# A change to a kernel

A Trainium2 kernel in raw Bass. Each change is traced through the code before it is run; then its result is given, and at the end why.

## The inputs

From the reference program:

~~~python
kernel_name = 'mk_vit_tower_cls_d2_tok_img256_r4_fed615'
~~~

The reference program's inputs, by name, type and shape:

~~~text
x: float32 [8, 64, 128, 64]
cls_tok: float32 [1, 1, 64]
L0_tok_W: float32 [64, 1152]
L0_attn_W_Q: float32 [64, 64]
L0_attn_W_K: float32 [64, 64]
L0_attn_W_V: float32 [64, 64]
L0_ffn_gate_w: float32 [64, 16]
L0_ffn_gate_b: float32 [16]
L0_ffn_w1: float32 [16, 64, 128]
L0_ffn_b1: float32 [16, 128]
L0_ffn_w2: float32 [16, 128, 64]
L0_ffn_b2: float32 [16, 64]
L0_ffn_gamma: float32 [64]
L0_ffn_beta: float32 [64]
L1_attn_W_qkv: float32 [192, 64]
L1_attn_b_qkv: float32 [192]
L1_attn_kln_w: float32 [16, 1, 4]
L1_attn_kln_b: float32 [16, 1, 4]
L1_attn_vln_w: float32 [16, 1, 4]
L1_attn_vln_b: float32 [16, 1, 4]
L1_attn_W_proj: float32 [64, 64]
L1_attn_b_proj: float32 [64]
L1_ffn_Wq_pk: float32 [64, 512]
L1_ffn_pk_keys: float32 [2, 64, 8, 32]
L1_ffn_Wq: float32 [64, 512]
L1_ffn_keys_table: float32 [32768, 64]
L1_ffn_values_table: float32 [32768, 64]
L1_ffn_Wo: float32 [512, 64]
~~~

## The kernel

This version passes the check below. Parts that the changes do not touch are left out, as marked.

~~~python
from contextlib import ExitStack
import numpy as np
import concourse.bass as bass
import concourse.mybir as mybir
from concourse.alu_op_type import AluOpType as ALU
F32 = mybir.dt.float32
F16 = mybir.dt.float16
BF16 = mybir.dt.bfloat16
ACT = mybir.ActivationFunctionType
AX_X = mybir.AxisListType.X
B, C_IN, T_IN, V_IN = 8, 64, 128, 64
D = 64
# ... lines 13 to 15 left out
P = 114
NI = 9
PAD = NI * P
G = NI * B
# ... lines 20 to 23 left out
H = 8
NK = 64
TOPK = 16
C3 = 3 * P
NC = G // 3
# ... lines 29 to 62 left out
class Chain:
    def __init__(self, eng, sem):
        self.eng, self.sem, self.n = eng, sem, 0
# ... lines 66 to 74 left out
    def restart(self):
        self.join()
        self.eng.sem_clear(self.sem)
        self.n = 0
def wait_alone(eng, sem, value, passed):
    eng.wait_ge(sem, value)
    eng.sem_inc(passed, 1)
# ... lines 82 to 86 left out
    def sem(name):
        return ctx.enter_context(nc.semaphore(phase + "_" + name))
    return sb, ps, sem
def embed(nc, t, d):
    with ExitStack() as ctx:
        sb, ps, sem = pool_of(ctx, nc, "embed")
# ... lines 93 to 101 left out
        s_x = [sem("x_in0"), sem("x_in1")]
        s_o = [sem("out_stored0"), sem("out_stored1")]
        s_ps, s_sb, s_passed = sem("tok_ps"), sem("tok_sb"), sem("waits_passed")
# ... lines 105 to 108 left out
        def _(sp):
# ... lines 110 to 122 left out
            with sp.Fori(0, B // 2) as i:
                ready = [sp.snap(i * 4 + 1), sp.snap(i * 4 + 3)]
                for k in range(2):
                    wait_alone(sp, s_ps, ready[k], s_passed)
                    sp.dma_start(xt[:, k, :, :, :], xv[i, k]).then_inc(s_x[k], 16)
        @block.tensor
        def _(pe):
# ... lines 130 to 136 left out
            pe.sem_inc(s_ps, 3)
            with pe.Fori(0, B // 2) as i:
                for k in range(2):
                    pe.wait_ge(s_x[k], (i + 1) * 16)
                    for half in range(2):
                        pe.wait_ge(s_sb, i * 4 + (2 * k + half + 1))
                        for vt in range(4):
                            n0 = 2 * (4 * half + vt)
                            for q in range(PATCH // 2):
                                xq = xt[:, k, q % 4, n0 + q // 4:n0 + q // 4 + 2, :].rearrange("p m v -> p (m v)")
                                mm = nc.tensor.matmul(psE[:, half, vt * D:(vt + 1) * D], xq, gw[:, q, :],
# ... lines 148 to 150 left out
        def _(dve):
# ... lines 152 to 154 left out
            dve.sem_inc(s_sb, 2)
            with dve.Fori(0, B // 2) as i:
# ... lines 157 to 163 left out
        def _(act):
            for k in range(2):
                act.sem_inc(s_o[k], 32)
            with act.Fori(0, B // 2) as i:
                for k in range(2):
                    act.wait_ge(s_sb, i * 4 + (2 * k + 4))
                    for n2 in range(2):
                        act.dma_start(h0[i, k, 1:SEQ, :].rearrange("(v vt two) o -> two v vt o", vt=8, two=2)[n2],
# ... lines 172 to 178 left out
def layer0_and_kv(nc, t, d, kvs):
    with ExitStack() as ctx:
        sb, ps, sem = pool_of(ctx, nc, "layer0")
# ... lines 182 to 220 left out
        s_c, s_load, s_store, s_passed = sem("consts_in"), sem("tile_in"), sem("tile_stored"), sem("waits_passed")
# ... lines 222 to 233 left out
        def _(sp):
# ... lines 235 to 239 left out
            for dst, src in loads:
                sp.dma_start(dst[:, :], src).then_inc(s_c, 16)
            sp.dma_start(w1[:, :, :], t["w1"]).then_inc(s_c, 16)
            sp.dma_start(w2[:, :, :], t["w2"]).then_inc(s_c, 16)
            with sp.Fori(0, NI) as i:
# ... lines 245 to 249 left out
                wait_alone(sp, s_kv, nxt, s_passed)
                wait_alone(sp, s_q3, nxt, s_passed)
# ... lines 252 to 255 left out
                wait_alone(sp, s_store, stored, s_passed)
        @block.tensor
        def _(pe):
            def to_T(src, into, n=B):
                for b in range(n):
                    mm = pe.transpose(into[0:src.shape[2], b // 4, (b % 4) * P:(b % 4 + 1) * P], src[:, b, :], ident[0:P, 0:P])
                return mm
            pe.wait_ge(s_c, 16 * 19)
            with pe.Fori(0, NI) as i:
                nxt = i + 1
                wait_alone(pe, s_xn, nxt, s_passed)
# ... lines 267 to 272 left out
                wait_alone(pe, s_qk, nxt, s_passed)
# ... lines 274 to 289 left out
                wait_alone(pe, s_x2, nxt, s_passed)
# ... lines 291 to 295 left out
                wait_alone(pe, s_gates, nxt, s_passed)
# ... lines 297 to 320 left out
                wait_alone(pe, s_x3, nxt, s_passed)
# ... lines 322 to 333 left out
        def _(act):
            act.wait_ge(s_c, 16 * 19)
            with act.Fori(0, NI) as i:
# ... lines 337 to 339 left out
                def copy_T(src, dst, s, rows=D):
                    for u in range(2):
                        ins = act.copy(dst[0:rows, u, :], src[0:rows, u, 0:HALF])
# ... lines 343 to 380 left out
        def _(dve):
# ... lines 382 to 386 left out
            c.restart()
            dve.wait_ge(s_c, 16 * 19)
            with dve.Fori(0, NI) as i:
# ... lines 390 to 412 left out
                for u in range(2):
                    src = psQ[0:P, u, :].rearrange("p (a e) -> p a e", e=32)
                    c.send(v.tensor_tensor(ra[:, 8 * u:8 * u + 8, :, :].rearrange("p a w e -> p (a w) e"), src,
                                           rope[:, 0, :].unsqueeze(1).to_broadcast([P, 16, 32]), ALU.mult))
                    c.send(v.tensor_tensor(rb[:, 8 * u:8 * u + 8, :, :].rearrange("p a w e -> p (a w) e"), src,
# ... lines 418 to 490 left out
                wait_alone(dve, s_kv, nxt, s_passed)
                c.restart()
def linear_attention(nc, t, d, kvs):
    with ExitStack() as ctx:
        sb, ps, sem = pool_of(ctx, nc, "linear")
# ... lines 496 to 503 left out
        s_c, s_load, s_store, s_passed = sem("consts_in"), sem("tile_in"), sem("tile_stored"), sem("waits_passed")
# ... lines 505 to 509 left out
        def _(sp):
            for dst, src in ((ident, t["ident"]), (headmask, t["headmask"]), (wp, t["wp3"]),
                             (bp, t["bp3"].to_broadcast([P, D]))):
                sp.dma_start(dst[:, :], src).then_inc(s_c, 16)
            with sp.Fori(0, NI) as i:
# ... lines 515 to 518 left out
                wait_alone(sp, s_xT, i + 1, s_passed)
                sp.dma_start(d["h2"][i], hb[:, :, :]).then_inc(s_store, 16)
                sp.dma_start(d["x4T"][:, 0:G * P].rearrange("o (i u n) -> i o u n", i=NI, u=2)[i], xT[:, :, :]).then_inc(s_store, 16)
                wait_alone(sp, s_store, i * 32 + 32, s_passed)
            sp.dma_start(d["x4T"][:, G * P:G * P + C3], xT[:, 0, 0:C3]).then_inc(s_store, 16)
            sp.wait_ge(s_store, NI * 32 + 16)
        @block.tensor
        def _(pe):
            pe.wait_ge(s_c, 64)
            pe.wait_ge(s_kvm, 1)
            with pe.Fori(0, NI) as i:
                nxt = i + 1
                wait_alone(pe, s_load, i * 64 + 64, s_passed)
# ... lines 532 to 540 left out
                wait_alone(pe, s_xn, nxt, s_passed)
# ... lines 542 to 545 left out
        def _(act):
            with act.Fori(0, NI) as i:
# ... lines 548 to 557 left out
        def _(dve):
# ... lines 559 to 561 left out
            dve.wait_ge(s_c, 64)
            v.tensor_tensor(kvs[:, :, :], kvs[:, :, :], headmask[:, :].unsqueeze(1).to_broadcast([D, B, D]),
                            ALU.mult).then_inc(s_kvm, 1)
            with dve.Fori(0, NI) as i:
# ... lines 566 to 586 left out
                v.tensor_tensor(xn[:, :, :], xn[:, :, :], std.unsqueeze(2).to_broadcast(full), ALU.mult).then_inc(s_xn, 1)
                c.restart()
KT = 32
LA = 4
UNITS_BEFORE = 16
UNITS = 32
FREE_AT = (2, 17, 22, 27)
def units_at(h, kt):
    if h >= 1 and kt == 7:
        return [("kv", h - 1)]
    if h >= 1 and kt == 12:
        return [("keysT", h - 1)]
    if kt not in FREE_AT:
        return []
    k = FREE_AT.index(kt)
    if h == 1:
        return [("query", k)]
    g = h // 6
    n = 4 * (h - (2, 6)[g]) + k
    if h in (2, 3, 6, 7) and n < 6:
        return [("score", n // 2, 2 * (n % 2) + g)]
    return []
FIRST_UNITS = [("query", k) for k in range(4)] + [("score", t, 2 * p + g) for g in range(2) for t in range(3) for p in range(2)]
LAST_UNITS = [("kv", H - 1), ("keysT", H - 1)]
STACK_AT = {4: 0, 9: 1, 14: 2}
ACT_BEHIND, DVE_BEHIND = 4, 3
PIECES = {1: "max0", 2: "max1", 4: "drop0", 5: "drop1", 7: "next0", 8: "next1", 10: "shift",
          12: "sums", 14: "smax", 15: "sdrop", 16: "snext", 18: "bound", 20: "parts", 27: "low", 29: "scale"}
def memory(nc, t, d, tab, s_tab):
    with ExitStack() as ctx:
        sb, ps, sem = pool_of(ctx, nc, "memory")
        ident, ident16 = sb("ident", [128, 128]), sb("ident16", [128, 128], F16)
        wqpk, pkeys = sb("wqpk", [D, 4, 128]), sb("pkeys", [128, 4, 4, NK])
        sel = sb("sel", [128, 2, 8, 128], F16)
        xT = sb("xT", [D, C3])
        qpk = sb("qpk", [128, 4, C3])
        sc = sb("sc", [P, 3, 2, H, NK])
        t16, tr = sb("t16", [P, 3, 2, TOPK]), sb("tr", [P, 3, 2, TOPK])
        tmp = sb("tmp", [P, 3, 2, NK])
        cand, ctmp = sb("cand", [P, 3, NCAND]), sb("ctmp", [P, 3, NCAND])
        c16, e16 = sb("c16", [P, 3, TOPK]), sb("e16", [P, 3, TOPK])
        thr = sb("thr", [P, 3, 3])
        rz = sb("rz", [P, 3])
        ab, lo32 = sb("ab", [P, 2, 3, NK]), sb("lo32", [P, 2, 3, NK])
        stk = sb("stk", [P, 2, 3, 5, 2, 32], F16)
        stack = sb("stack", [128, 2, 4, C3], F16)
        scale = sb("scale", [P, 4, 3])
        ew, ww = sb("ew", [128, 4, C3]), sb("ww", [128, 4, C3])
        kvT = sb("kvT", [128, C3])
        kvo = sb("kvo", [P, 2, 3, 2 * D])
        kT = sb("kT", [D, 2, C3])
        psS = ps("psS", [128, 4, 512])
        psKV = ps("psKV", [128, 2, 512])
        psT = ps("psT", [128, 4, 2, P], F16)
        psM = ps("psM", [128, 512])
        s_c, s_x, s_passed, s_id = sem("consts_in"), sem("chunk_in"), sem("waits_passed"), sem("ident16")
        s_sum, s_exp, s_weight = sem("sums"), sem("exps"), sem("weights")
        s_acc, s_kvT = sem("head_product"), sem("head_product_sb")
        s_unit, s_unit_used = sem("unit"), sem("unit_used")
        s_T, s_T_used = sem("stack_ps"), sem("stack_sb")
        s_sel_chain = sem("selection_chain")
        s_bound, s_ex, s_parts, s_hi, s_lo, s_stk = sem("bound"), sem("ex"), sem("parts"), sem("hi"), sem("lo"), sem("stk")
        s_kvo, s_kT = sem("kv_scaled"), sem("keysT_sb")
        s_stored = [sem("stored0"), sem("stored1")]
        block = ctx.enter_context(nc.Block())
        @block.sync
        def _(sp):
            sp.dma_start(ident[:, :], t["ident"]).then_inc(s_c, 16)
            sp.dma_start(wqpk[:, :, :], t["wqpk"].rearrange("d (k n) -> d k n", k=4)).then_inc(s_c, 16)
            sp.dma_start(sel[:, :, :, :], t["sel"].rearrange("r (o s m) -> r o s m", o=2, s=8)).then_inc(s_c, 16)
            sp.wait_ge(s_id, 1)
            for blk in range(4):
                for k in range(4):
                    sp.dma_start(pkeys[32 * k:32 * k + 32, blk, k, :],
                                 t["pkeys"][(4 * blk + k) * 32:(4 * blk + k + 1) * 32, :]).then_inc(s_c, 16)
            sp.dma_start(xT[:, :], d["x4T"][:, 0:C3]).then_inc(s_x, 16)
            for k in range(2):
                sp.sem_inc(s_stored[k], 32)
            sp.wait_ge(s_unit, 4)
            with sp.Fori(0, NC) as c:
# ... lines 667 to 674 stand in the diff
        @block.tensor
        def _(pe):
            def sums(c, n):
                h, kt = (n // KT) % H, n % KT
                v, q = kt // 8, kt % 8
                pe.matmul(psS[:, n % 4, 0:C3], sel[:, v % 2, q, :], stack[:, h % 2, v, :],
                          start=True, stop=True).then_inc(s_sum, 1)
            def unit(c, j, u):
                kind = u[0]
                pe.wait_ge(s_unit_used, c * UNITS + (UNITS_BEFORE + j) if not (type(c) is int) else UNITS_BEFORE + j)
                if kind == "query":
                    if type(c) is int:
                        pe.wait_ge(s_x, 16)
                    else:
                        pe.wait_ge(s_x, c * 16 + 32)
                    mm = pe.matmul(psM[:, 0:C3], wqpk[:, u[1], :], xT[:, :], start=True, stop=True)
                elif kind == "score":
                    _, ti, blk = u
                    mm = pe.matmul(psM[0:P, 0:4 * NK], qpk[:, blk, ti * P:(ti + 1) * P],
                                   pkeys[:, blk, :, :].rearrange("r k n -> r (k n)"), start=True, stop=True)
                elif kind == "kv":
                    wait_alone(pe, s_kvT, c * H + (u[1] + 1 + 2), s_passed)
                    for ti in range(3):
                        mm = pe.transpose(psM[0:P, ti * 128:(ti + 1) * 128], kvT[:, ti * P:(ti + 1) * P], ident[:, :])
                else:
                    wait_alone(pe, s_kvo, c * H + (u[1] + 1), s_passed)
                    for ti in range(3):
                        mm = pe.transpose(psM[0:D, ti * P:(ti + 1) * P], kvo[:, u[1] % 2, ti, 0:D], ident[0:P, 0:P])
                mm.then_inc(s_unit, 1)
            def turn(c, h, ti):
                one = type(c) is int
                if ti == 0:
                    if one:
                        pe.wait_ge(s_stk, h + 1)
                    else:
                        wait_alone(pe, s_stk, c * H + (h + 1), s_passed)
                if one:
                    if ti:
                        pe.wait_ge(s_T_used, 3 * h + ti)
                else:
                    wait_alone(pe, s_T_used, c * (3 * H) + (3 * h + ti), s_passed)
                for v in range(4):
                    mm = pe.transpose(psT[:, v, 0, :], stk[:, h % 2, ti, v:v + 2, :, :].rearrange("p v w e -> p (v w e)"),
                                      ident16[0:P, 0:P])
                mm.then_inc(s_T, 1)
            pe.wait_ge(s_c, 16 * 19)
            for j, u in enumerate(FIRST_UNITS):
                unit(0, j - UNITS_BEFORE, u)
            pe.wait_ge(s_id, 2)
            for ti in range(3):
                turn(0, 0, ti)
            pe.wait_ge(s_T_used, 3)
            for n in range(LA):
                sums(0, n)
            pe.wait_ge(s_tab, 16 * H)
            with pe.Fori(0, NC) as c:
                j = 0
                for h in range(H):
                    for kt in range(KT):
                        n = h * KT + kt
                        if kt == 0:
                            pe.wait_ge(s_kvT, c * H + (h + 1))
                        pe.wait_ge(s_weight, c * (H * KT) + (n + 1))
                        mm = pe.matmul(psKV[:, h % 2, 0:C3], tab[h][:, kt, :], ww[:, n % 4, :],
                                       start=(kt == 0), stop=(kt == KT - 1))
                        if kt == KT - 1:
                            mm.then_inc(s_acc, 1)
                        if kt == KT - LA:
                            pe.wait_ge(s_T_used, c * (3 * H) + 3 * (h + 2))
                        sums(c, n + LA)
                        for u in units_at(h, kt):
                            unit(c, j, u)
                            j += 1
                        if kt in STACK_AT:
                            turn(c, h + 1, STACK_AT[kt])
                for u in LAST_UNITS:
                    unit(c, j, u)
                    j += 1
                assert j == UNITS
        @block.scalar
        def _(act):
            def unit(c, j, u):
                kind = u[0]
                one = type(c) is int
                if kind == "kv":
                    return
                act.wait_ge(s_unit, UNITS_BEFORE + j + 1 if one else c * UNITS + (UNITS_BEFORE + j + 1))
                if kind == "query":
                    act.copy(qpk[:, u[1], :], psM[:, 0:C3]).then_inc(s_unit_used, 1)
                elif kind == "score":
# ... lines 765 to 770 left out
                else:
                    h = u[1]
                    act.wait_ge(s_stored[h % 2], c * (16 * H) + 32 * (h // 2 + 1))
                    act.copy(kT[:, h % 2, :], psM[0:D, 0:C3]).then_inc(s_kT, 1)
                    act.wait_ge(s_kT, c * H + (h + 1))
                    act.sem_inc(s_unit_used, 1)
# ... lines 777 to 790 left out
            def low(c, s):
# ... lines 792 to 794 left out
                src = ab[:, 0, :, 0:32]
                act.copy(stk[:, s % 2, :, 4, 0, :], src)
                act.mul(stk[:, s % 2, :, 4, 1, :], lo32[:, 0, :, 0:32], 2048.0).then_inc(s_stk, 1)
            act.sem_inc(s_kvT, 2)
# ... lines 799 to 806 left out
            with act.Fori(0, NC) as c:
                j = 0
                for h in range(H):
                    for kt in range(KT):
                        n = h * KT + kt
                        act.wait_ge(s_sum, c * (H * KT) + (n + 1))
                        act.activation(ew[:, n % 4, :], psS[:, n % 4, 0:C3], ACT.Exp).then_inc(s_exp, 1)
                        if h and kt == ACT_BEHIND + 1:
                            act.wait_ge(s_acc, c * H + h)
                            act.copy(kvT[:, :], psKV[:, (h - 1) % 2, 0:C3]).then_inc(s_kvT, 1)
                        for u in units_at(h, kt - ACT_BEHIND):
                            unit(c, j, u)
                            j += 1
                        if kt - ACT_BEHIND in STACK_AT:
                            from_turn(c, h + 1, STACK_AT[kt - ACT_BEHIND])
                        if kt == 23:
                            roots(c, h + 2)
                        if kt == 25:
                            high(c, h + 2)
                        if kt == 30:
                            low(c, h + 2)
                act.wait_ge(s_acc, c * H + H)
                act.copy(kvT[:, :], psKV[:, 1, 0:C3]).then_inc(s_kvT, 1)
# ... lines 830 to 833 left out
        def _(dve):
# ... lines 835 to 838 left out
            def piece(c, s, what):
                h = s % H
                one = type(c) is int
                rows = [(ti, w) for ti in range(3) for w in range(2)]
                ch.join()
                if what == "max0" and not one:
                    if s >= H:
                        wait_alone(dve, s_unit_used, c * UNITS + (UNITS_BEFORE + SCORES_A), s_passed)
                    elif s == 4:
                        wait_alone(dve, s_unit_used, c * UNITS + (UNITS_BEFORE + SCORES_B - UNITS), s_passed)
                if what in ("max0", "max1"):
                    for ti, w in rows[3 * int(what[-1]):][:3]:
                        ch.send(v.max(t16[:, ti, w, 0:8], sc[:, ti, w, h, :]))
                elif what in ("drop0", "drop1"):
                    for ti, w in rows[3 * int(what[-1]):][:3]:
                        ch.send(v.match_replace(tmp[:, ti, w, :], t16[:, ti, w, 0:8], sc[:, ti, w, h, :], -3.0e38))
                elif what in ("next0", "next1"):
                    for ti, w in rows[3 * int(what[-1]):][:3]:
                        ch.send(v.max(t16[:, ti, w, 8:16], tmp[:, ti, w, :]))
                elif what == "shift":
                    if not one:
                        wait_alone(dve, s_stk, c * H + s, s_passed)
                    elif s:
# ... lines 862 to 866 left out
                elif what == "sums":
# ... lines 868 to 870 left out
                        ch.send(v.tensor_tensor(dst, tr[:, :, 0, a:a + na].unsqueeze(3).to_broadcast([P, 3, na, nb]),
                                                tr[:, :, 1, 0:nb].unsqueeze(2).to_broadcast([P, 3, na, nb]), ALU.add))
                        o += na * nb
                elif what == "smax":
                    for ti in range(3):
                        ch.send(v.max(c16[:, ti, 0:8], cand[:, ti, :]))
                elif what == "sdrop":
                    for ti in range(3):
                        ch.send(v.match_replace(ctmp[:, ti, :], c16[:, ti, 0:8], cand[:, ti, :], -3.0e38))
                elif what == "snext":
                    for ti in range(3):
                        ch.send(v.max(c16[:, ti, 8:16], ctmp[:, ti, :]))
                elif what == "bound":
                    ch(v.tensor_scalar(thr[:, 0, :], c16[:, :, TOPK - 1], 1.0 + 2.0 ** -20, -(2.0 ** -16), ALU.mult, ALU.add))
                    ch(v.tensor_scalar(thr[:, 0, :], thr[:, 0, :], -87.0, None, ALU.max))
                    v.tensor_scalar(thr[:, 1, :], thr[:, 0, :], SHIFT, None, ALU.add).then_inc(s_bound, 1)
                    if one:
                        dve.wait_ge(s_bound, at(c, s))
                    else:
                        wait_alone(dve, s_bound, at(c, s), s_passed)
                elif what == "parts":
                    ch(v.tensor_tensor(ab[:, 0, :, :], ab[:, 0, :, :], thr[:, 1, :].unsqueeze(2).to_broadcast([P, 3, NK]), ALU.subtract))
                    if not one:
                        wait_alone(dve, s_T, c * (3 * H) + 3 * (s - 1), s_passed)
                    v.tensor_scalar(ab[:, :, :, :], ab[:, :, :, :], -30000.0, None, ALU.max).then_inc(s_parts, 1)
                elif what == "low":
                    if one:
                        dve.wait_ge(s_hi, at(c, s))
                    else:
                        wait_alone(dve, s_hi, at(c, s), s_passed)
                    for w in range(2):
                        ins = v.tensor_tensor(lo32[:, w, :, :].rearrange("p t (u e) -> p t u e", u=2),
                                              ab[:, w, :, :].rearrange("p t (u e) -> p t u e", u=2),
                                              stk[:, s % 2, :, w:w + 3:2, 0, :], ALU.subtract)
                    ins.then_inc(s_lo, 1)
                elif what == "scale":
                    if one:
                        dve.wait_ge(s_ex, at(c, s))
                    else:
                        wait_alone(dve, s_ex, at(c, s), s_passed)
                    ch(v.tensor_reduce(rz[:, :], e16[:, :, :], AX_X, ALU.add))
                    ch(v.reciprocal(rz[:, :], rz[:, :]))
                    ch.send(v.tensor_tensor(scale[:, s % 4, :], thr[:, 2, :], rz[:, :], ALU.mult))
            def unit(c, j, u):
                if u[0] != "kv":
                    return
                h = u[1]
                ch.join()
                dve.wait_ge(s_stored[h % 2], c * (16 * H) + 32 * (h // 2 + 1))
                dve.wait_ge(s_unit, c * UNITS + (UNITS_BEFORE + j + 1))
                v.tensor_tensor(kvo[:, h % 2, :, :], psM[0:P, 0:3 * 128].rearrange("p (t n) -> p t n", t=3),
                                scale[:, h % 4, :].unsqueeze(2).to_broadcast([P, 3, 128]), ALU.mult).then_inc(s_kvo, 1)
                dve.wait_ge(s_kvo, c * H + (h + 1))
                dve.sem_inc(s_unit_used, 1)
            v.memset(pkeys[:, :, :, :], 0.0).then_inc(s_id, 1)
            dve.wait_ge(s_c, 16 * 19)
            v.tensor_copy(ident16[:, :], ident[:, :]).then_inc(s_id, 1)
            dve.wait_ge(s_unit_used, UNITS_BEFORE)
            for s in range(2):
                for what in PIECES.values():
                    piece(0, s, what)
            ch.restart()
            with dve.Fori(0, NC) as c:
                j = 0
                for h in range(H):
                    for kt in range(KT):
                        n = h * KT + kt
                        dve.wait_ge(s_exp, c * (H * KT) + (n + 1))
                        v.scalar_tensor_tensor(ww[:, n % 4, :], psS[:, n % 4, 0:C3], -SHIFT, ew[:, n % 4, :],
                                               ALU.is_ge, ALU.mult).then_inc(s_weight, 1)
                        for u in units_at(h, kt - DVE_BEHIND):
                            unit(c, j, u)
                            j += 1
                        if kt in PIECES:
                            piece(c, h + 2, PIECES[kt])
                for u in LAST_UNITS:
                    unit(c, j, u)
                    j += 1
                ch.restart()
NU = NI * (NI // 3 + 1) // 2
# ... lines 951 to 984 stand in the diff
        NB = 4
        ident, ident_b = sb("ident", [128, 128]), sb("ident_b", [128, 128], BF16)
        causal, causal_b = sb("causal", [P, 2, P]), sb("causal_b", [P, 2, P], BF16)
        xb = sb("xb", [D, PAD])
        wq, wo = sb("wq", [D, NB, D]), sb("wo", [D + 1, NB, D + 1])
        kA, qA = sb("kA", [D + 1, NB, PAD]), sb("qA", [D + 1, 2, PAD])
        vA = sb("vA", [P, NB, NI, D + 1])
        mx, m3 = sb("mx", [P, NI, NI // 3]), sb("m3", [P, NI])
        nm = sb("nm", [P, NI, D + 1])
        ex = sb("ex", [P, 3, C3])
        oT = sb("oT", [D + 1, 2, C3])
        rz, yh = sb("rz", [P, 3]), sb("yh", [P, 3, D])
        y = sb("y", [P, NI, D])
        psA, psB, psO = ps("psA", [128, 2, 512]), ps("psB", [128, 2, 512]), ps("psO", [128, 2, 512])
        psM, psY = ps("psM", [128, 512]), ps("psY", [128, 512])
        s_c, s_set, s_bf, s_passed = sem("consts_in"), sem("buffers_set"), sem("bf16_set"), sem("waits_passed")
        s_in = [sem(f"head_in{k}") for k in range(NB)]
        s_x, s_q, s_done = sem("x_in"), sem("queries_made"), sem("head_done")
        s_misc, s_misc_used = sem("misc"), sem("misc_used")
        s_row, s_row_used, s_neg = sem("row"), sem("row_used"), sem("maxima")
        s_col, s_exp, s_pv = sem("col"), sem("exps"), sem("pv")
# ... lines 1006 to 1012 stand in the diff
            sp.dma_start(ident[:, :], t["ident"]).then_inc(s_c, 16)
# ... lines 1014 to 1032 stand in the diff
            set_one = Chain(pool, s_set)
            set_one(v.memset(kA[D:D + 1, :, :], 1.0))
            set_one(v.memset(vA[:, :, :, :], 1.0))
            set_one(v.memset(nm[:, :, :], 0.0))
            set_one(v.memset(wo[:, :, :], 0.0))
            set_one(v.memset(wo[D:D + 1, :, D:D + 1], 1.0))
            with pool.Fori(0, B) as b:
                pool.dma_start(y[:, :, :], d["h2"].rearrange("i p b o -> b p i o")[b]).then_inc(s_yin, 16)
                wait_alone(pool, s_yd, b * N_3 + N_3, s_passed)
                pool.dma_start(out[b, 0:(NI - 1) * P, :].rearrange("(i p) o -> p i o", p=P), y[:, 0:NI - 1, :]).then_inc(s_stored, 16)
                pool.dma_start(out[b, (NI - 1) * P:SEQ, :], y[0:P - 1, NI - 1, :]).then_inc(s_stored, 16)
                wait_alone(pool, s_stored, b * 32 + 32, s_passed)
        @block.tensor
        def _(pe):
# ... lines 1047 to 1062 stand in the diff
                            pe.wait_ge(s_neg, b * N_3 + (3 * h + u + 1))
                            for ti in range(3):
                                mm = pe.matmul(psM[0:D + 1, ti * P:(ti + 1) * P], nm[:, 3 * u + ti, :], ident[0:P, 0:P],
                                               start=True, stop=True)
                        mm.then_inc(s_misc, 1)
# ... lines 1068 to 1074 stand in the diff
                        mm = pe.matmul(psA[0:P, n % 2, 0:cols], qA[0:D, k, i * P:(i + 1) * P],
                                       kA[0:D, w, kc * C3:kc * C3 + cols], start=True, stop=not diag)
                        if diag:
                            mm = pe.matmul(psA[0:P, n % 2, cols - P:cols], ident_b[0:P, 0:P], causal_b[:, 0, :],
                                           start=False, stop=True)
                        mm.then_inc(s_row, 1)
# ... lines 1081 to 1087 stand in the diff
                        diag = j >= 3 * qc
                        mm = pe.matmul(psB[0:P, n % 2, 0:cols], kA[:, w, j * P:(j + 1) * P],
                                       qA[:, k, i0 * P:(3 * qc + 3) * P], start=True, stop=not diag)
                        if diag:
                            mm = pe.matmul(psB[0:P, n % 2, 0:P], ident_b[0:P, 0:P], causal_b[:, 1, :], start=False, stop=True)
                        mm.then_inc(s_col, 1)
                    elif kind == "pv":
                        j, qc = COL_UNITS[u]
                        m = 3 * h + qc
                        if j == 0:
                            pe.wait_ge(s_oT, b * N_3 + (m + 1))
                        pe.wait_ge(s_exp, b * N_U + (n + 3))
                        i0 = max(j, 3 * qc)
                        cols = (3 * qc + 3 - i0) * P
                        pe.matmul(psO[0:D + 1, m % 2, C3 - cols:C3], vA[:, w, j, :], ex[:, n % 3, 0:cols],
                                  start=(j == 0), stop=(j == 3 * qc + 2)).then_inc(s_pv, 1)
                    else:
                        m = 3 * h + u
                        pe.wait_ge(s_y_used, b * N_3 + (m + 1))
                        pe.wait_ge(s_oT, b * N_3 + (m + 3))
                        for ti in range(3):
# ... lines 1109 to 1132 stand in the diff
                        cols = (3 * qc + 3 - max(j, 3 * qc)) * P
                        act.wait_ge(s_col, b * N_U + (n + 1))
                        act.wait_ge(s_pv, b * N_U + (n + 1))
                        act.activation(ex[:, n % 3, 0:cols], psB[0:P, n % 2, 0:cols], ACT.Exp).then_inc(s_exp, 1)
                    elif kind == "out":
                        m = 3 * h + u
# ... lines 1139 to 1144 stand in the diff
            v = nc.vector
            dve.wait_ge(s_c, 32)
            v.tensor_copy(ident_b[:, :], ident[:, :]).then_inc(s_bf, 1)
            v.tensor_copy(causal_b[:, :, :], causal[:, :, :]).then_inc(s_bf, 1)
            dve.sem_inc(s_row_used, 2)
# ... lines 1150 to 1156 stand in the diff
                        i, kc = ROW_UNITS[u]
                        cols = min(3, i + 1 - 3 * kc) * P
                        dve.wait_ge(s_row, b * N_U + (n + 1))
                        v.tensor_reduce(mx[:, i, kc:kc + 1], psA[0:P, n % 2, 0:cols], AX_X, ALU.max).then_inc(s_row_used, 1)
                        if i % 3 == 2 and kc == i // 3:
                            r = i // 3
                            tiles = slice(3 * r, 3 * r + 3)
# ... lines 1164 to 1170 stand in the diff
                        tiles = slice(3 * u, 3 * u + 3)
                        dve.wait_ge(s_y, b * N_3 + (m + 3))
                        if h == 0 and u == 0:
                            dve.wait_ge(s_yin, b * 16 + 16)
                        yv = psY[0:P, 0:3 * (D + 1)].rearrange("p (t e) -> p t e", t=3)
                        c(v.reciprocal(rz[:, :], yv[:, :, D]))
                        v.tensor_tensor(yh[:, :, :], yv[:, :, 0:D], rz[:, :].unsqueeze(2).to_broadcast([P, 3, D]),
                                        ALU.mult).then_inc(s_y_used, 1)
                        dve.wait_ge(s_y_used, b * N_3 + (m + 2))
                        if m:
                            dve.wait_ge(s_yd, b * N_3 + m)
                        v.tensor_tensor(y[:, tiles, :], y[:, tiles, :], yh[:, :, :], ALU.add).then_inc(s_yd, 1)
# ... lines 1183 to 1188 stand in the diff
    for h in range(H):
        for kt in range(KT):
            for u in units_at(h, kt):
                n += 1
                if u[0] == "score":
                    last[u[2] % 2] = n
    return last[0], last[1]
SCORES_A, SCORES_B = count_units()
def lay_out(a):
    def c(x):
        return np.ascontiguousarray(x)
    o = {}
    o["x"] = lay_out_x(a["x"])
    o["cls_tok"] = c(a["cls_tok"][0])
    o["L0_tok_W"] = c(a["L0_tok_W"].reshape(D, 2, PATCH // 2 + 1, C_IN).transpose(1, 2, 3, 0).reshape(18, C_IN * D))
    eo = np.concatenate([np.arange(0, D, 2), np.arange(1, D, 2)])
    o["wqk"] = c(np.concatenate([a["L0_attn_W_Q"][:, eo], a["L0_attn_W_K"][:, eo]], 1))
    o["wv"] = c(a["L0_attn_W_V"])
    o["gate_w"], o["gate_b"] = c(a["L0_ffn_gate_w"]), c(a["L0_ffn_gate_b"][None])
    o["w1"], o["b1"] = c(a["L0_ffn_w1"].transpose(1, 0, 2)), c(a["L0_ffn_b1"].T)
    o["w2"], o["b2"] = c(a["L0_ffn_w2"].transpose(1, 0, 2)), c(a["L0_ffn_b2"])
    o["ln_g"], o["ln_b"] = c(a["L0_ffn_gamma"][None]), c(a["L0_ffn_beta"][None])
    w = a["L1_attn_W_qkv"].reshape(16, 3, 4, D)
    bq = a["L1_attn_b_qkv"].reshape(16, 3, 4)
    o["wq3"] = c(w[:, 0].reshape(D, D).T)
    o["wkv3"] = c(w[:, 1:].transpose(1, 0, 2, 3).reshape(2 * D, D).T)
    o["bq3"] = c(bq[:, 0].reshape(D, 1))
    o["bkv3"] = c(bq[:, 1:].transpose(1, 0, 2).reshape(1, 2 * D))
    for k, n in (("hln_w", "w"), ("hln_b", "b")):
        o[k] = c(np.concatenate([a["L1_attn_kln_" + n].reshape(1, D), a["L1_attn_vln_" + n].reshape(1, D)], 1))
    o["wp3"], o["bp3"] = c(a["L1_attn_W_proj"].T), c(a["L1_attn_b_proj"][None])
    o["wqpk"] = c(a["L1_ffn_Wq_pk"])
    keys = a["L1_ffn_pk_keys"].transpose(0, 2, 3, 1)
    o["pkeys"] = c(keys.reshape(2 * H * 32, NK))
    o["wq"] = c(a["L1_ffn_Wq"].reshape(D, H, D).transpose(1, 0, 2))
    o["wo"] = c(a["L1_ffn_Wo"].reshape(H, D, D))
    tab = np.concatenate([a["L1_ffn_keys_table"], a["L1_ffn_values_table"]], 1)
    tab = tab.reshape(H, 2, 8, 4, 2, 32, 2 * D)
    tab = np.stack([tab[:, 0, :, :, 0], tab[:, 0, :, :, 1], tab[:, 1, :, :, 1], tab[:, 1, :, :, 0]], 1)
    o["table"] = c(tab.transpose(3, 4, 0, 1, 2, 5).reshape(128, H, KT, 2 * D))
    return o
def build(nc, t, out):
# ... lines 1231 to 1237 stand in the diff
        tab = [ctx.enter_context(nc.sbuf_tensor(f"table{h}", [128, KT, 2 * D], F32)) for h in range(H)]
        s_tab = ctx.enter_context(nc.semaphore("table_in"))
        with nc.Block() as block:
            @block.gpsimd
            def _(pool):
                for h in range(H):
                    pool.dma_start(tab[h][:, :, :], t["table"][:, h, :, :]).then_inc(s_tab, 16)
        embed(nc, t, d)
        layer0_and_kv(nc, t, d, kvs)
        linear_attention(nc, t, d, kvs)
        memory(nc, t, d, tab, s_tab)
    attention(nc, t, d, out)
def kernel(**inputs):
    from concourse import bacc, bass_utils
    arrays = {**lay_out({k: np.asarray(v) for k, v in inputs.items()}), **constants()}
    nc = bacc.Bacc("TRN2", target_bir_lowering=False, num_devices=1)
    t = {k: nc.dram_tensor(f"in_{k}_dram", a.shape, mybir.dt.from_np(a.dtype), kind="ExternalInput").ap()
         for k, a in arrays.items()}
    out = nc.dram_tensor("out_dram", (B, SEQ, D), F32, kind="ExternalOutput").ap()
    build(nc, t, out)
    result = bass_utils.run_bass_kernel_spmd(nc, [{f"in_{k}_dram": a for k, a in arrays.items()}], core_ids=[0])
    return result.results[0]["out_dram"]
~~~

## The check

Each version is built for the chip and then run in the instruction-level simulator with its race detector on. The run must end, and the outputs must be finite and agree with the reference within bounds. A version can fail by a data race, a semaphore race, a deadlock, NaN or inf, wrong values, a read of memory that it has not written, or a refusal by the build. The simulator fills memory that was never written with NaN and refuses most reads of bytes that still belong to an earlier tile.

## Change 1, to the kernel above

~~~diff
--- before.py
+++ after.py
@@ -667,8 +667,8 @@
                 sp.dma_start(xT[:, :], d["x4T"].rearrange("o (c n) -> c o n", n=C3)[c + 1]).then_inc(s_x, 16)
                 for h in range(H):
                     wait_alone(sp, s_kT, c * H + (h + 1), s_passed)
-                    sp.dma_start(d["KT"][h].rearrange("o (c n) -> c o n", n=C3)[c], kT[:, h % 2, :]).then_inc(s_stored[h % 2], 16)
-                    sp.dma_start(d["V"][h].rearrange("(c t) p o -> c p t o", t=3)[c], kvo[:, h % 2, :, D:2 * D]
+                    sp.dma_start(d["KT"][h, :, 0:G * P].rearrange("o (c n) -> c o n", n=C3)[c], kT[:, h % 2, :]).then_inc(s_stored[h % 2], 16)
+                    sp.dma_start(d["V"][h, 0:G].rearrange("(c t) p o -> c p t o", t=3)[c], kvo[:, h % 2, :, D:2 * D]
                                  ).then_inc(s_stored[h % 2], 16)
             for k in range(2):
                 sp.wait_ge(s_stored[k], 32 + 32 * NC * H // 2)
@@ -951,34 +951,31 @@
 ROW_UNITS = [(i, kc) for i in range(NI) for kc in range(i // 3 + 1)]
 COL_UNITS = [(j, qc) for qc in range(NI // 3) for j in range(3 * qc + 3)]
 def attention_order():
-    o = [("query", 0, k) for k in range(3)] + [("row", 0, u) for u in range(NU)]
-    o += [("turn", 0, 0), ("turn", 0, 1), ("col", 0, 0), ("col", 0, 1)]
+    first = [("query", 0, k) for k in range(3)] + [("row", 0, u) for u in range(NU)]
+    first += [("turn", 0, 0), ("turn", 0, 1), ("col", 0, 0), ("col", 0, 1)]
+    o = []
     for h in range(H):
         rows = 0
         for u in range(NU):
             o.append(("pv", h, u))
-            if u == 2 or u == 8 or u == NU - 1:
-                last = ("out", h, (2, 8, NU - 1).index(u))
             if u in (3, 9):
-                o.append(last)
-            if u + 2 < NU:
-                o.append(("col", h, u + 2))
-            elif h + 1 < H:
-                o.append(("col", h + 1, u + 2 - NU))
+                o.append(("out", h, (3, 9).index(u)))
+            o.append(("col", h + (u + 2) // NU, (u + 2) % NU))
+            if u < 3:
+                o.append(("query", h + 1, u))
             if u == 4:
                 o.append(("turn", h, 2))
-            if h + 1 < H:
-                if u < 3:
-                    o.append(("query", h + 1, u))
-                while rows < min(NU, u * 6 // 5):
-                    o.append(("row", h + 1, rows))
-                    rows += 1
-                if u in (8, 12):
-                    o.append(("turn", h + 1, (8, 12).index(u)))
-        o.append(last)
-    return o
-def misc_at(order, what):
-    return [o for o in order if o[0] in ("query", "turn")].index(what)
+            while rows < min(NU, u * 6 // 5):
+                o.append(("row", h + 1, rows))
+                rows += 1
+            if u in (8, 12):
+                o.append(("turn", h + 1, (8, 12).index(u)))
+        o.append(("out", h, 2))
+    return first, o
+def misc_at(kind, h, u):
+    if kind == "query":
+        return u if h == 0 else 6 * h - 1 + u
+    return 6 * h + 3 + u if u < 2 else 6 * (h + 1) + 2
 def attention(nc, t, d, out):
     with ExitStack() as ctx:
         sb, ps, sem = pool_of(ctx, nc, "attn")
@@ -1006,7 +1003,7 @@
         s_o, s_oT, s_y, s_y_used = sem("o"), sem("oT"), sem("y"), sem("y_used")
         s_yin, s_yd, s_stored, s_chain = sem("y_in"), sem("y_done"), sem("stored"), sem("dve_chain")
         block = ctx.enter_context(nc.Block())
-        order = attention_order()
+        first, order = attention_order()
         N_U, N_3, N_M = H * NU, 3 * H, 6 * H
         @block.sync
         def _(sp):
@@ -1014,19 +1011,28 @@
             sp.dma_start(causal[:, :, :], t["causal"]).then_inc(s_c, 16)
             sp.wait_ge(s_set, 5)
             sp.sem_inc(s_done, NB)
-            sp.sem_inc(s_q, 1)
+            sp.dma_start(d["KT"][0, :, G * P:], d["KT"][0, :, 0:P]).then_inc(s_c, 16)
+            sp.dma_start(d["V"][0, G:G + 1], d["V"][0, 0:1]).then_inc(s_c, 16)
+            sp.wait_ge(s_c, 64)
+            def load_x(b, ahead):
+                src = d["x4T"][:, ahead * P:(ahead + G) * P].rearrange("o (i b p) -> b o i p", b=B, p=P)
+                sp.dma_start(xb[:, :].rearrange("o (i p) -> o i p", p=P), src[b]).then_inc(s_x, 16)
+            def load_head(b, ahead, h, w):
+                kt = d["KT"][h, :, ahead * P:(ahead + G) * P].rearrange("o (i b p) -> b o i p", b=B, p=P)
+                sp.dma_start(kA[0:D, w, :].rearrange("o (i p) -> o i p", p=P), kt[b]).then_inc(s_in[w], 16)
+                vt = d["V"][h, ahead:ahead + G].rearrange("(i b) p o -> b p i o", b=B)
+                sp.dma_start(vA[:, w, :, 0:D], vt[b]).then_inc(s_in[w], 16)
+                sp.dma_start(wq[:, w, :], t["wq"][h]).then_inc(s_in[w], 16)
+                sp.dma_start(wo[0:D, w, 0:D], t["wo"][h]).then_inc(s_in[w], 16)
+            load_x(0, 0)
+            load_head(0, 0, 0, 0)
             with sp.Fori(0, B) as b:
-                wait_alone(sp, s_q, b * H + 1, s_passed)
-                sp.dma_start(xb[:, :].rearrange("o (i p) -> o i p", p=P),
-                             d["x4T"][:, 0:G * P].rearrange("o (i b p) -> b o i p", b=B, p=P)[b]).then_inc(s_x, 16)
-                for h in range(H):
-                    k = h % NB
+                for h in range(1, H + 1):
+                    if h == H:
+                        wait_alone(sp, s_q, b * H + H, s_passed)
+                        load_x(b, 1)
                     wait_alone(sp, s_done, b * H + (h + 1), s_passed)
-                    sp.dma_start(kA[0:D, k, :].rearrange("o (i p) -> o i p", p=P),
-                                 d["KT"][h].rearrange("o (i b p) -> b o i p", b=B, p=P)[b]).then_inc(s_in[k], 16)
-                    sp.dma_start(vA[:, k, :, 0:D], d["V"][h].rearrange("(i b) p o -> b p i o", b=B)[b]).then_inc(s_in[k], 16)
-                    sp.dma_start(wq[:, k, :], t["wq"][h]).then_inc(s_in[k], 16)
-                    sp.dma_start(wo[0:D, k, 0:D], t["wo"][h]).then_inc(s_in[k], 16)
+                    load_head(b, h // H, h % H, h % NB)
         @block.gpsimd
         def _(pool):
             v = nc.gpsimd
@@ -1047,16 +1053,14 @@
             pe.wait_ge(s_c, 32)
             pe.wait_ge(s_set, 5)
             pe.wait_ge(s_bf, 2)
-            with pe.Fori(0, B) as b:
-                misc = 0
+            def steps(b, order):
                 for kind, h, u in order:
                     k, w, n = h % 2, h % NB, h * NU + u
                     if kind in ("query", "turn"):
-                        wait_alone(pe, s_misc_used, b * N_M + (misc + 1), s_passed)
-                        misc += 1
+                        wait_alone(pe, s_misc_used, b * N_M + (misc_at(kind, h, u) + 1), s_passed)
                         if kind == "query":
                             if u == 0:
-                                wait_alone(pe, s_x, b * 16 + 16, s_passed)
+                                wait_alone(pe, s_x, b * 16 + 16 * (1 + h // H), s_passed)
                                 wait_alone(pe, s_in[w], b * (64 * H // NB) + 64 * (h // NB + 1), s_passed)
                             mm = pe.matmul(psM[0:D, 0:C3], wq[:, w, :], xb[:, u * C3:(u + 1) * C3], start=True, stop=True)
                         else:
@@ -1068,7 +1072,7 @@
                     elif kind == "row":
                         i, kc = ROW_UNITS[u]
                         if u < 3 or u in (3, 9):
-                            pe.wait_ge(s_misc_used, b * N_M + (misc_at(order, ("query", h, i // 3)) + 2))
+                            pe.wait_ge(s_misc_used, b * N_M + (misc_at("query", h, i // 3) + 2))
                         pe.wait_ge(s_row_used, b * N_U + (n + 1))
                         cols = min(3, i + 1 - 3 * kc) * P
                         diag = kc == i // 3
@@ -1081,7 +1085,7 @@
                     elif kind == "col":
                         j, qc = COL_UNITS[u]
                         if u in (0, 3, 9):
-                            pe.wait_ge(s_misc_used, b * N_M + (misc_at(order, ("turn", h, qc)) + 2))
+                            pe.wait_ge(s_misc_used, b * N_M + (misc_at("turn", h, qc) + 2))
                         pe.wait_ge(s_exp, b * N_U + (n + 1))
                         i0 = max(j, 3 * qc)
                         cols = (3 * qc + 3 - i0) * P
@@ -1109,24 +1113,24 @@
                             mm = pe.matmul(psY[0:P, ti * (D + 1):(ti + 1) * (D + 1)], oT[:, m % 2, ti * P:(ti + 1) * P],
                                            wo[:, w, :], start=True, stop=True)
                         mm.then_inc(s_y, 1)
+            steps(0, first)
+            with pe.Fori(0, B) as b:
+                steps(b, order)
         @block.scalar
         def _(act):
             act.sem_inc(s_exp, 2)
             act.sem_inc(s_misc_used, 1)
             act.sem_inc(s_oT, 2)
-            with act.Fori(0, B) as b:
-                misc = 0
+            def steps(b, order):
                 for kind, h, u in order:
                     k, n = h % 2, h * NU + u
                     if kind == "query":
-                        act.wait_ge(s_misc, b * N_M + (misc + 1))
-                        misc += 1
+                        act.wait_ge(s_misc, b * N_M + (misc_at(kind, h, u) + 1))
                         act.mul(qA[0:D, k, u * C3:(u + 1) * C3], psM[0:D, 0:C3], D ** -0.5).then_inc(s_misc_used, 1)
                         if u == 2:
                             act.sem_inc(s_q, 1)
                     elif kind == "turn":
-                        act.wait_ge(s_misc, b * N_M + (misc + 1))
-                        misc += 1
+                        act.wait_ge(s_misc, b * N_M + (misc_at(kind, h, u) + 1))
                         act.copy(qA[D:D + 1, k, u * C3:(u + 1) * C3], psM[D:D + 1, 0:C3]).then_inc(s_misc_used, 1)
                     elif kind == "col":
                         j, qc = COL_UNITS[u]
@@ -1139,6 +1143,9 @@
                         act.wait_ge(s_pv, b * N_U + (h * NU + (3, 9, NU)[u] + 3))
                         act.wait_ge(s_y, b * N_3 + (m + 1))
                         act.copy(oT[:, m % 2, :], psO[0:D + 1, m % 2, 0:C3]).then_inc(s_oT, 1)
+            steps(0, first)
+            with act.Fori(0, B) as b:
+                steps(b, order)
         @block.vector
         def _(dve):
             c = Chain(dve, s_chain)
@@ -1150,7 +1157,7 @@
             dve.sem_inc(s_y_used, 1)
             dve.sem_inc(s_pv, 3)
             dve.sem_inc(s_y, 2)
-            with dve.Fori(0, B) as b:
+            def steps(b, order):
                 for kind, h, u in order:
                     k, n = h % 2, h * NU + u
                     if kind == "row":
@@ -1164,7 +1171,7 @@
                             dve.wait_ge(s_row_used, b * N_U + (n + 3))
                             c(v.tensor_reduce(m3[:, tiles], mx[:, tiles, 0:r + 1], AX_X, ALU.max))
                             if h:
-                                dve.wait_ge(s_misc, b * N_M + (misc_at(order, ("turn", h - 1, r)) + 1))
+                                dve.wait_ge(s_misc, b * N_M + (misc_at("turn", h - 1, r) + 1))
                             v.tensor_scalar(nm[:, tiles, D], m3[:, tiles], -1.0, None, ALU.mult).then_inc(s_neg, 1)
                     elif kind == "out":
                         m = 3 * h + u
@@ -1183,6 +1190,10 @@
                         if u == 2:
                             dve.wait_ge(s_yd, b * N_3 + (m + 1))
                             dve.sem_inc(s_done, 1)
+            steps(0, first)
+            c.restart()
+            with dve.Fori(0, B) as b:
+                steps(b, order)
                 c.restart()
 def count_units():
     n, last = 0, {}
@@ -1231,7 +1242,7 @@
     d = {}
     for name, shape in (("gw", [PATCH, C_IN * D]), ("h0", [B, PAD, D]), ("h1", [NI, P, B, D]), ("x3", [NI, P, B, D]),
                         ("x3T", [NI, D, 2, HALF]), ("q3T", [NI, D, 2, HALF]), ("h2", [NI, P, B, D]),
-                        ("x4T", [D, (NC + 1) * C3]), ("KT", [H, D, G * P]), ("V", [H, G, P, D])):
+                        ("x4T", [D, (NC + 1) * C3]), ("KT", [H, D, (G + 1) * P]), ("V", [H, G + 1, P, D])):
         d[name] = nc.dram_tensor("scratch_" + name, shape, F32, kind="Internal").ap()
     with ExitStack() as ctx:
         kvs = ctx.enter_context(nc.sbuf_tensor("kv_sums", [D, B, D], F32))
~~~

### Trace

1. Hunks in order.
   - Memory phase stores now slice `0:G*P` and `0:G`, because KT and V grow by one group.
   - `attention_order` returns `first, order`. `order` always carries head h+1, up to head 8. `misc_at` becomes a formula.
   - SP drops `sem_inc(s_q, 1)`. It adds two DRAM copies that increment `s_c`, a wait for 64, loads before the loop, and loads for heads 1..8.
   - PE, Act and DVE run `steps(0, first)` and then the loop. PE's `s_x` wait gains `h // H`. DVE adds a `c.restart()`.
   - Scratch shapes become `(G + 1) * P` and `G + 1`.

2. Shapes. G = 72, P = 114, NC = 24, C3 = 342. NC*C3 = 8208 = 72*114, so the `(c n)` split of `0:G*P` is exact. V[h, 0:72] splits into 24 chunks of 3. KT has 73 groups and x4T has 75. With `ahead` = 1, groups 1..72 are viewed as `(i b)`, and index b gives group 8i+b+1, which is batch b+1. At b = 7 the last is group 72. For x4T, linear attention's final store fills it. For KT[0] and V[0], the new copies fill it from group 0. Only head 0 is read ahead (`h % H` = 0), so the other heads' unwritten tails stay unread. `sp.wait_ge(s_c, 64)` is the total of four DMAs, so both copies land before any load. This closes.

3. `misc_at` against the list. `first` has queries 0,1,2 and turns 3,4. Trip h emits queries (h+1,0..2) at 6h+5..7, turn (h,2) at 6h+8, and turns (h+1,0),(h+1,1) at 6h+9 and 6h+10.
   - Formula: 6(h+1)-1+u = 6h+5+u; 6(h+1)+2 = 6h+8; 6(h+1)+3+u = 6h+9+u. All agree.
   - Head 8 at b = 0: queries 47,48,49, turn (7,2) 50, turns 51,52. Batch 1's head 0 turns come out at 48+3 and 48+4, the same numbers, and query (1,0) at 53 follows. Agreement holds across the back edge.

4. Does slot parity survive head 8? n = 144 gives n%2 = 0 and n%3 = 0. m = 24 is even, 8%2 = 0 and 8%4 = 0. So qA, psA, psB, ex, psO and w select the slots that head 0 of the next trip uses. Col units 144 and 145 are emitted at u = 16, 17 of h = 7, and the next trip begins with pv 0 waiting `s_exp` ≥ 144+3: two initial counts plus exp number 145. Correct.

5. Heads on SP.
   - `s_done` begins at 4. Loading head h needs head h-4 finished: 4 + 8b + (h-3) = 8b+h+1, as waited. Head 8 waits 8b+9, which is head 4 done.
   - `s_in[0]` gets 64 for head 0, 128 for head 4, 192 for head 8. PE waits 64*(8//4+1) = 192. In trip 1, head 4 waits 128+128 = 256, and SP's fourth load on that slot brings 256.
   - `s_q`: head 0 gives 1 in `first`, heads 1..7 bring 8. `load_x(b, 1)` waits 8b+8, so xb is overwritten only after head 7's three queries; Act's increment follows its `s_misc` wait on PE's last read.
   - `s_x` at head 8 is 16b+32, matching the second load.
   - Could this cycle? Head 7's queries come in h = 6 and need only head 7's earlier load. Head 8's queries come in h = 7, after out (4,2). No cycle.

6. DVE on nm, mx and m3. At h = 8, `if h` waits for turn (7, r): indices 45, 46 and 50. Turn (7,2) is issued at u = 4 and row 17 of head 8 at u = 15, so no deadlock. For head 1 in trip 1, turn (0,0) gives 48+3+1 = 52, which is head 8's turn 51 completed. m3 is rewritten after `s_row` from a row that PE issued behind that turn, so it is ordered. Turn (h+1,0) at u = 8 follows nine rows and turn (h+1,1) needs row 8, already issued.

7. y and the tail. Head 8 has no out step, so y is not touched early, and trip b+1's first out still waits `s_yin` at 16b+32. The chain restarts before the loop and again at the end of the loop body, so its static counts begin at zero each trip. In the last trip the spare head's rows, turns and two cols read finite data, and PE's waits consume its loads.

8. Now `s_c`. Its increments were `ident` +16 and `causal` +16, a total of 32. PE and DVE still say `pe.wait_ge(s_c, 32)` and `dve.wait_ge(s_c, 32)`. Between the causal load and the new copies SP has only `sp.wait_ge(s_set, 5)` and `sp.sem_inc(s_done, NB)`. Does `s_set` imply that ident and causal landed? It comes from Pool's chain of five memsets, and Pool's printed lines from `v = nc.gpsimd` to the memsets hold no `s_c` wait. So nothing makes the copies wait for the first two DMAs or for the 32-waits to pass.

9. Values: ident landed (16), causal still in flight, KT copy landed (16) gives 32. DVE then passes and runs `v.tensor_copy(causal_b[:, :, :], causal[:, :, :])` on a tile not yet loaded; PE may pass likewise. Does sharing SP's queue help? The Trainium skill's DMA page says completion is not FIFO per issuing engine, and that DMAs in flight on one semaphore can fill one another's count. So 32 was a total and is now a partial count that different increments can meet. The later `sp.wait_ge(s_c, 64)` protects neither DVE's casts nor the two waits for 32.

10. Could the timing hide it? The memsets probably delay the copies, so values may come out right in a run. Ordering is still absent, and a race detector judges ordering. Elsewhere, waits such as `16 * 19` in the memory phase take the full total, so they do not share this flaw.

11. Weighing. Counts, slots, shapes and the spare group all close. The one open place is `s_c`: waits for 32 on DVE and PE with four unordered DMA increments. The forecast is a semaphore race near the start of the attention phase. The unordered read of `causal` is its consequence and ranks behind it.

Verdict before the run: it fails with a semaphore race (chance of passing: 14 in 100).

### Result

The version failed with a semaphore race.

~~~text
SemaphoreRace: SP (I-6900) increments semaphore 184:attn_consts_in from 32 to 48 and is not ordered after DVE (I-10224)'s wait for it >= 32, which can be met by SP (I-6896) (incremented it to 16), SP (I-6897) (incremented it to 32) and also by SP (I-6897) (incremented it to 32) and this update: on hardware the wait may pass after either.
~~~

## Trying a fix

Steps 8 and 9 found this: on attn_consts_in, SP's I-6900, likely the KT copy, is the 32 to 48 increment unordered after DVE I-10224's wait for 32. DVE and PE must wait for the full 64, as SP does, so every increment counts.

~~~diff
--- before.py
+++ after.py
@@ -1051,5 +1051,5 @@
         @block.tensor
         def _(pe):
-            pe.wait_ge(s_c, 32)
+            pe.wait_ge(s_c, 64)
             pe.wait_ge(s_set, 5)
             pe.wait_ge(s_bf, 2)
@@ -1151,5 +1151,5 @@
             c = Chain(dve, s_chain)
             v = nc.vector
-            dve.wait_ge(s_c, 32)
+            dve.wait_ge(s_c, 64)
             v.tensor_copy(ident_b[:, :], ident[:, :]).then_inc(s_bf, 1)
             v.tensor_copy(causal_b[:, :, :], causal[:, :, :]).then_inc(s_bf, 1)
~~~

Four DMAs give exactly 64, so no increment is left outside either wait, and ident and causal have landed before their readers. The copies need only s_set, whose Pool memsets wait for neither PE nor DVE in the printed code, so no cycle appears. The remaining risk is a second fault in the cross-trip prefetch that this early race hid; the counts, slots and shapes of that prefetch agree, which favours a pass. Chance of passing: 88 in 100.

The patched version passed the check.

The run confirms that with both waits at 64 the check finds neither the race nor a later fault; the patched version was not run on a chip. The patch cures the fault and keeps the whole change. It gives up an overlap: DVE's casts now also wait for the two DRAM copies, whose data they do not need there. Neither raised wait was tested alone.

## Why change 1 failed

Before the change, 32 was all that `ident` and `causal` ever added to `s_c`, so both waits stood for both loads; the total alone protected them.

The deciding rule comes from the message and from the Trainium skill's DMA page: DMAs in flight on one semaphore can fill each other's count, and completion is not FIFO per issuing engine. A chip could thus cast `causal` or `ident` before all of it has landed.

The trace in hindsight. Steps 8 and 9 decided it, and both hold. The recounted numbers hold too: turns (7, r) at 45, 46 and 50, head 8's queries at 47 to 49, the `s_exp` wait of 147, and the fourth load of slot 0 at 256. Step 9 left out that PE also has `pe.wait_ge(s_bf, 2)`, which holds it behind DVE's casts. Step 10's memset delay was a guess and carried no weight in the finding. The patched version's pass settles, for the simulator, the doubts about head 8, the spare group and the loop crossing, which it keeps unchanged.

To carry over. When a change adds DMA increments to an existing semaphore, look for every engine that waits on its old total. Raise each such wait to the new total, or give the new DMAs a semaphore of their own, or check that the new increments are ordered after that wait or after the increments that it counted, for example by a wait for the old total on the issuing engine before it issues the new DMAs. A wait for the new total on the issuing engine, placed after the new DMAs, does not by itself protect another engine's wait for the old total.
